# A change to a kernel

A Trainium2 kernel in Tile. Each change is traced through the code before it is run; then its result is given, and at the end why.

## The inputs

The reference program's inputs, by name, type and shape:

~~~text
x: float32 [1, 256, 512]
ctx_2048: float32 [1, 4096, 512]
L0_xattn_wq: float32 [512, 2048]
L0_xattn_wk: float32 [512, 512]
L0_xattn_wv: float32 [512, 512]
L0_xattn_wo: float32 [2048, 512]
L0_xattn_wk_ctx: float32 [512, 512]
L0_xattn_wv_ctx: float32 [512, 512]
L0_xattn_q_norm_w: float32 [128]
L0_xattn_k_norm_w: float32 [128]
L0_attn_W_in: float32 [2320, 512]
L0_attn_conv_w: float32 [1280, 4]
L0_attn_conv_b: float32 [1280]
L0_attn_dt_bias: float32 [16]
L0_attn_A_log: float32 [16]
L0_attn_D: float32 [16]
L0_attn_norm_weight: float32 [1024]
L0_attn_W_out: float32 [512, 1024]
L0_ffn_gate_w: float32 [512, 32]
L0_ffn_wg: float32 [32, 512, 192]
L0_ffn_wu: float32 [32, 512, 192]
L0_ffn_wd: float32 [32, 192, 512]
L0_ffn_sg: float32 [512, 384]
L0_ffn_su: float32 [512, 384]
L0_ffn_sd: float32 [384, 512]
~~~

## The kernel

This version passes the check below. Parts that the changes do not touch are left out, as marked.

~~~python
from contextlib import ExitStack
import numpy as np
import concourse.bass as bass
import concourse.tile as tile
from concourse import mybir
from concourse.ap import dram_disjoint_views
from concourse.masks import make_identity
from concourse._compat import with_exitstack
FP = mybir.dt.float32
U32 = mybir.dt.uint32
I32 = mybir.dt.int32
AF = mybir.ActivationFunctionType
# ... lines 13 to 15 left out
P = 128
L = 256
NT = L // P
DM = 512
KD = DM // P
T = 4096
CK = 512
NC = T // CK
NH = 16
NKV = 4
REP = NH // NKV
HD = 128
HALF = HD // 2
SCALE = 1.0 / float(np.sqrt(HD))
THETA = 10000.0
MASKED = -1.0e30
# ... lines 32 to 45 left out
REST = FE - P
NP = NE // 2
WGU = KD * 2 * FE
NHELD = 5
HEAD = 4
TAIL = 6
ROUNDS = L // P
def rope_tables():
    inv = (1.0 / np.float32(THETA) ** (np.arange(0, HD, 2, dtype=np.float32) / np.float32(HD))).astype(np.float32)
    freqs = np.outer(np.arange(L, dtype=np.float32), inv).astype(np.float32)
    return np.stack([np.cos(freqs), np.sin(freqs)], axis=1).astype(np.float32)
@with_exitstack
def perceiver_layer(ctx: ExitStack, tc: tile.TileContext, a: dict, out: bass.AP):
    nc = tc.nc
    V, S, G, TE = nc.vector, nc.scalar, nc.gpsimd, nc.tensor
# ... lines 61 to 75 stand in the diff
    V.tensor_tensor(nb[:, 0:1], nb[:, 0:1], nb[:, 1:2], ALU.mult)
    small_scores = const.tile([1, 1], I32, name="small_scores")
    V.tensor_scalar(small_scores, nb[:, 0:1], BOUND / float(np.sqrt(HD)), None, ALU.is_le)
    ident = const.tile([P, P], FP, name="ident")
    make_identity(nc, ident)
    ones = const.tile([P, P], FP, name="ones")
# ... lines 82 to 91 stand in the diff
                    pattern=[[1, P]], channel_multiplier=-1)
# ... lines 93 to 104 stand in the diff
        kvp = ctx.enter_context(tc.tile_pool(name="kvp", bufs=2))
        keep = ctx.enter_context(tc.tile_pool(name="keep", bufs=1))
        xn = keep.tile([P, NT, DM], FP, name="xn")
        xT = keep.tile([P, KD, L], FP, name="xT")
        oacc = keep.tile([P, NT, NKV, REP * P], FP, name="oacc")
        lacc = keep.tile([P, NT, NKV, REP * P], FP, name="lacc")
        conv_w = keep.tile([P, XCT, CONV], FP, name="conv_w")
        conv_b = keep.tile([P, XCT], FP, name="conv_b")
        norm_w = keep.tile([P, DIT], FP, name="norm_w")
        dt_bias, a_log, d_bc, ea = (keep.tile([P, SH], FP, name=n) for n in ("dt_bias", "a_log", "d_bc", "ea"))
        i8 = keep.tile([P, NT, 8], U32, name="i8")
        row = keep.tile([P, NT, TOPK], U32, name="row")
        row_y = keep.tile([P, NT, TOPK], U32, name="row_y")
        most = keep.tile([1, 1], FP, name="most")
        crowded = keep.tile([1, 1], I32, name="crowded")
        def carve(tl, *shapes):
            dims = " ".join(f"d{i}" for i in range(len(tl.shape) - 1))
            tl = tl if len(tl.shape) == 2 else tl.rearrange(f"p {dims} -> p ({dims})")
            out, at = [], 0
            for shape in shapes:
                n = int(np.prod(shape))
                v = tl[:, at:at + n]
                at += n
                if len(shape) == 2:
                    v = v.rearrange("p (a b) -> p a b", b=shape[1])
                elif len(shape) == 3:
                    v = v.rearrange("p (a b c) -> p a b c", b=shape[1], c=shape[2])
                out.append(v)
            assert at <= tl.shape[1]
            return out
        def ring(views):
            state = [0]
            def take():
                state[0] += 1
                return views[(state[0] - 1) % len(views)]
            return take
        def wpiece(src, name):
            n = src.shape[1]
            w = wpool.tile([P, KD, 512], FP, tag="w", name=name)
            nc.sync.dma_start(w[:, :, :n], src.rearrange("(k p) n -> p k n", p=P))
            return w
        def power_half(dst, src, scale, eps, n):
            v = small.tile([P, NH], FP, tag="pv", name="pv")
            V.tensor_scalar(v[:, :n], src, scale, eps, ALU.mult, ALU.add)
            G.tensor_tensor(dst, v[:, :n], mhalf[:, :n], ALU.pow)
        def layernorm(t):
            st = small.tile([P, 6], FP, tag="bn", name="bn")
            V.bn_stats(st, x_sb[:, t, :])
            mv = small.tile([P, 2], FP, tag="mv", name="mv")
            V.bn_aggr(mv, st)
            rs = small.tile([P, 1], FP, tag="rs", name="rs")
            power_half(rs, mv[:, 1:2], 1.0, 1e-5, 1)
            V.tensor_scalar(xn[:, t, :], x_sb[:, t, :], mv[:, 0:1], rs, ALU.subtract, ALU.mult)
        def turn_xn(t, tp):
            for k in range(KD):
                TE.transpose(tp[:, k * P:(k + 1) * P], xn[:, t, k * P:(k + 1) * P], ident)
            V.tensor_copy(xT[:, :, t * P:(t + 1) * P], tp.rearrange("p (k n) -> p k n", k=KD))
        def project(ps, lhs, rhs_of):
            for k in range(KD):
                TE.matmul(ps, lhs(k), rhs_of(k), start=(k == 0), stop=(k == KD - 1))
        actx = ctx.enter_context(ExitStack())
        pool = lambda name, bufs, **kw: actx.enter_context(tc.tile_pool(name=name, bufs=bufs, **kw))
# ... lines 167 to 172 left out
        qT = qp.tile([P, NT, NH, P], FP, tag="qT", name="qT")
        aT = qT
        ctx_tiles = {0: ctx0}
        def load_ctx(c):
            ct = ctxp.tile([P, KD, CK], FP, tag="ctx", name="ctx")
            nc.sync.dma_start(ct, a["ctxT"][:, c * CK:(c + 1) * CK].rearrange("(k p) n -> p k n", p=P))
            ctx_tiles[c] = ct
        wk = wpiece(a["wk"], "wk")
        wq = [wpiece(a["wq"][:, 0:512], "wq0")]
        wv = wpiece(a["wv"], "wv")
        wq += [wpiece(a["wq"][:, j * 512:(j + 1) * 512], f"wq{j}") for j in range(1, 4)]
        load_ctx(1)
        def head_rms(raw, r):
            sq = krp.tile([P, REP, HD], FP, tag="sq", name="sq")
            G.tensor_tensor(sq, raw, raw, ALU.mult)
            ss = small.tile([P, REP], FP, tag="ss", name="ss")
# ... lines 189 to 195 stand in the diff
            kv[c + 1] = (kT, v)
            kns = {}
            def key_piece(i):
                ps = ps_mm.tile([P, 512], FP, tag="mm", name="ps_k")
                project(ps, lambda k: ct[:, k, i * P:(i + 1) * P], lambda k: wkc[:, k, :])
                raw = krp.tile([P, NKV, HD], FP, tag="kraw", name="kraw")
                S.copy(raw, ps.rearrange("p (h d) -> p h d", d=HD))
                r = small.tile([P, REP], FP, tag="r", name="r")
                head_rms(raw, r)
                kn = krp.tile([P, NKV, HD], FP, tag="kn", name="kn")
                G.tensor_tensor(kn, raw, r.unsqueeze(2).to_broadcast([P, NKV, HD]), ALU.mult)
                kns[i] = kn
            def key_transpose(i):
                tp = ps_tp.tile([P, NKV, P], FP, tag="tp", name="kTp")
                kn = kns.pop(i)
                for h in range(NKV):
                    TE.transpose(tp[:, h, :], kn[:, h, :], ident)
                S.activation(kT[:, :, i * P:(i + 1) * P], tp, AF.Copy, scale=kw_col)
# ... lines 214 to 258 stand in the diff
            o = norm_rope(ps.rearrange("p (h d) -> p h d", d=HD), t, tb)
            def turn():
                tp = ps_tp.tile([P, REP, P], FP, tag="tp", name="selfT")
                for h in range(REP):
                    TE.transpose(tp[:, h, :], o[:, h, :], ident)
                S.copy(dst, tp)
            return turn
# ... lines 266 to 290 stand in the diff
            e0, e1 = n * per, min((n + 1) * per, ROUNDS * NE)
            nc.sync.dma_start(xg[e0 * P:e1 * P, :].rearrange("(e p) d -> p e d", p=P),
                              xn[:, 0:1, :].to_broadcast([P, e1 - e0, DM]))
            if n == 0:
                for y in (ye, ye2):
                    nc.sync.dma_start(y[(NE - TAIL) * P:, :].rearrange("(e p) d -> p e d", p=P),
                                      xn[:, 0:1, :].to_broadcast([P, TAIL + 1, DM]))
        S.dma_start(conv_w, a["conv_w"])
        S.dma_start(conv_b, a["conv_b"])
        S.dma_start(norm_w, a["norm_weight"])
        for v, name in ((dt_bias, "dt_bias"), (a_log, "A_log"), (d_bc, "D")):
            S.dma_start(v, a[name].partition_broadcast(P))
        wo = [wpiece(a["wo"][j * 512:(j + 1) * 512, :], f"wo{j}") for j in range(4)]
        w_x0, w_x1 = (wpiece(a["W_inT"][:, c0:c0 + 512], f"w_in{c0}") for c0 in (1024, 1536))
        heads4 = lambda g: slice(g * REP, (g + 1) * REP)
        def keys_of(s, t):
            return t + 1 if s == 0 else CK // P
        def bounded_attention(beside):
            pp = pool("pp", 4)
            bq = small.tile([P, 3], FP, tag="bq", name="bq", bufs=1)
            V.tensor_reduce(bq[:, 0:1], qw_bc, AX.X, ALU.max, apply_absolute_value=True)
            V.tensor_reduce(bq[:, 1:2], kw_bc, AX.X, ALU.max, apply_absolute_value=True)
            shift = bq[:, 2:3]
            V.tensor_scalar(shift, bq[:, 0:1], bq[:, 1:2], -float(np.sqrt(HD)), ALU.mult, ALU.mult)
            V.tensor_scalar(shift, shift, BOUND, None, ALU.add)
            outs = {}
            def scores(s, g, t, i):
                kT, _ = kv[s]
                sc = ps_sc.tile([P, REP * P], FP, tag="sc", name="scT")
                TE.matmul(sc, kT[:, g, i * P:(i + 1) * P], qT[:, t, heads4(g), :].rearrange("p h q -> p (h q)"),
                          start=True, stop=True)
                pr = pp.tile([P, REP * P], FP, tag="pr", name="prT")
                S.activation(pr, sc, AF.Exp, bias=shift, scale=SCALE)
                if s == 0 and i == t:
                    p3 = pr.rearrange("p (h q) -> p h q", q=P)
                    V.tensor_tensor(p3, p3, upper.unsqueeze(1).to_broadcast([P, REP, P]), ALU.mult)
# ... lines 327 to 329 left out
                else:
                    V.tensor_tensor(la, la, pr, ALU.add)
                return pr
            def values(s, g, t, i, pr):
                _, v = kv[s]
                n = keys_of(s, t)
                if i == 0:
                    outs[g, t] = ps_o.tile([P, REP * P], FP, tag="o", name="oT")
                TE.matmul(outs[g, t], v[:, i, g * HD:(g + 1) * HD], pr, start=(i == 0), stop=(i == n - 1))
                if i == n - 1:
                    ov = oacc[:, t, g, :]
                    if s == 0:
                        V.tensor_copy(ov, outs.pop((g, t)))
                    else:
                        V.tensor_tensor(ov, outs.pop((g, t)), ov, ALU.add)
                    if s == NC:
                        ps = ps_sc.tile([P, REP * P], FP, tag="sc", name="ps_l")
                        TE.matmul(ps, ones, lacc[:, t, g, :], start=True, stop=True)
                        rl = lacc[:, t, g, :]
                        V.reciprocal(rl, ps)
                        V.tensor_tensor(aT[:, t, heads4(g), :].rearrange("p h q -> p (h q)"), ov, rl, ALU.mult)
            pending = []
            for s in range(NC + 1):
                if s < NC:
                    steps = [(s, g, t, i) for g in range(NKV) for t in range(NT) for i in range(keys_of(s, t))]
                else:
                    steps = [(s, g, t, i) for t in range(NT) for g in range(NKV) for i in range(keys_of(s, t))]
                extra = []
                if 0 < s < NC:
                    extra = context_steps(s)
                    if s + 1 < NC:
                        extra.append(lambda: load_ctx(s + 1))
# ... lines 362 to 367 stand in the diff
                    if s < NC:
                        while done < len(extra) * (n + 1) // len(steps):
                            extra[done]()
                            done += 1
                    elif n > len(steps) // NT + 1:
                        for f in beside():
                            f()
            for p in pending:
                values(*p)
        def general_attention():
# ... lines 378 to 388 stand in the diff
                            f()
                        clear(s - 1)
                        if s + 1 < NC:
                            load_ctx(s + 1)
                    kT, v = kv[s]
                    st = {k: stp.tile([P, NU], FP, tag=k, name=f"g{k}") for k in ("m", "neg", "l", "corr", "sum")}
                    stats[s] = st
                    for t in range(NT):
                        nk = keys_of(s, t)
                        width = nk * P
                        for hp in range(NH // 2):
                            i0 = t * NH + hp * 2
                            cols = slice(i0, i0 + 2)
                            g = hp * 2 // REP
                            sc = ps_s2.tile([P, 2, CK], FP, tag="sc2", name="sc")
                            for j in range(2):
                                TE.matmul(sc[:, j, :width], qT[:, t, hp * 2 + j, :], kT[:, g, :width],
                                          start=True, stop=True)
                            if s == 0:
                                V.tensor_tensor(sc[:, :, width - P:width], sc[:, :, width - P:width],
                                                cmask.unsqueeze(1).to_broadcast([P, 2, P]), ALU.add)
                                V.tensor_reduce(st["m"][:, cols], sc[:, :, :width], AX.X, ALU.max)
                            else:
                                mx = small.tile([P, 2], FP, tag="mx", name="mx")
                                V.tensor_reduce(mx, sc[:, :, :width], AX.X, ALU.max)
                                V.tensor_tensor(st["m"][:, cols], stats[s - 1]["m"][:, cols], mx, ALU.max)
                            V.tensor_scalar(st["neg"][:, cols], st["m"][:, cols], -SCALE, None, ALU.mult)
# ... lines 416 to 420 left out
                            if s > 0:
                                d = small.tile([P, 2], FP, tag="d", name="d")
                                V.tensor_tensor(d, stats[s - 1]["m"][:, cols], st["m"][:, cols], ALU.subtract)
                                S.activation(st["corr"][:, cols], d, AF.Exp, scale=SCALE)
                            pts = []
                            for j in range(2):
                                tp = ps_tp.tile([P, CK // P, P], FP, tag="tp", name="pT")
# ... lines 428 to 430 left out
                                (V.tensor_copy if j == 0 else S.copy)(pt[:, :nk, :], tp[:, :nk, :])
                                pts.append(pt)
                            pv = ps_mm.tile([P, 2, HD], FP, tag="mm", name="pv")
                            for j in range(2):
                                for i in range(nk):
                                    TE.matmul(pv[:, j, :], pts[j][:, i, :], v[:, i, g * HD:(g + 1) * HD],
# ... lines 437 to 439 left out
                            else:
                                for j in range(2):
                                    oj = o_sb[:, t, hp * 2 + j, :]
                                    V.scalar_tensor_tensor(oj, oj, st["corr"][:, i0 + j:i0 + j + 1], pv[:, j, :],
                                                           ALU.mult, ALU.add)
                    if s == 0:
                        V.tensor_copy(st["l"], st["sum"])
                    else:
                        V.tensor_tensor(st["l"], stats[s - 1]["l"], st["corr"], ALU.mult)
                        V.tensor_tensor(st["l"], st["l"], st["sum"], ALU.add)
                rl = stp.tile([P, NU], FP, tag="corr", name="grl")
                V.reciprocal(rl, stats[NC]["l"])
                for t in range(NT):
                    for hq in range(NH // 4):
                        i0 = t * NH + hq * 4
                        ov = o_sb[:, t, hq * 4:hq * 4 + 4, :]
                        V.tensor_tensor(ov, ov, rl[:, i0:i0 + 4].unsqueeze(2).to_broadcast([P, 4, HD]), ALU.mult)
# ... lines 457 to 459 left out
                        S.copy(aT[:, t, hq * 4:hq * 4 + 4, :], tp)
        ps_o = pool("ps_oT", 2, space=PSUM) if bounded else None
        m = {}
        banks = ring([(ps_mm, "mm")])
# ... lines 464 to 466 left out
        def mamba_memory():
            m["lm"], = carve(ctxp.tile([P, KD, CK], FP, tag="ctx", name="lm"), (SH, P))
            m["w_bcd"] = ctxp.tile([P, KD, CK], FP, tag="ctx", name="w_bcd")
            nc.sync.dma_start(m["w_bcd"][:, :, 0:272], a["W_inT"][:, 2048:2320].rearrange("(k p) n -> p k n", p=P))
            m["ru"] = ring([krp.tile([P, REP, HD], FP, tag="sq", name="ru") for _ in range(2)])
            off = [krp.tile([P, REP, HD], FP, tag="kn", name="off") for _ in range(2)]
            m["off"] = ring([o.rearrange("p h d -> p (h d)") for o in off])
            gu = krp.tile([P, REP, HD], FP, tag="kraw", name="gu")
            m["sh"] = krp.tile([P, REP, HD], FP, tag="kraw", name="sh").rearrange("p h d -> p (h d)")
            for t, (tag, shape) in enumerate((("kT", [P, NKV, CK]), ("v", [P, CK // P, NKV * HD]))):
                tl = kvp.tile(shape, FP, tag=tag, name=f"xc{t}")
                names = ("vdt", "nab", "u", "z", "z2", "ser", "dt", "dA", "acs", "tot", "decay", "e1")
                m["xc", t], *sm = carve(tl, (XCT, P), *[(SH,)] * len(names))
                m.update({(n, t): v for n, v in zip(names, sm)})
                m["gu", t] = gu[:, t, :]
                m["kv", t] = tl
            m["xraw"], = carve(lacc[:, 0], (XCT, P + CONV - 1))
            m["zs"] = wvc.rearrange("p (t k) n -> p t (k n)", t=NT)
            m["xt"] = wkc.rearrange("p (t k) n -> p t (k n)", t=NT)
            m["xdt"] = ctx0.rearrange("p (t k) n -> p t (k n)", t=NT)
            m["xdd"], m["s0"], m["y", 0], m["yT", 0] = carve(qT, (DI,), (DI,), (DI,), (DIT, P))
            m["y", 1], m["yT", 1] = carve(qT, (DI,), (DIT, P))
            G.memset(m["xraw"][:, :, 0:CONV - 1], 0.0)
            S.activation(ea, a_log, AF.Exp)
        heads = lambda ap: ap.rearrange("p (h e) -> p h e", e=SP)
        tok = lambda t: slice(t * P, (t + 1) * P)
        def project_out(t):
            def piece(j):
                if j == 0:
                    m["ps_o", t] = bank("ps_o")
                for h in range(4 * j, 4 * j + 4):
                    TE.matmul(m["ps_o", t], aT[:, t, h, :], wo[j][:, h % 4, :], start=(h == 0), stop=(h == NH - 1))
                if j == 3:
                    V.tensor_tensor(x_sb[:, t, :], m["ps_o", t], x_sb[:, t, :], ALU.add)
                    layernorm(t)
            return [lambda j=j: piece(j) for j in range(4)]
        def steps_of(t):
            vdt, nab, u, z, z2, ser, dt, dA, acs = (m[n, t] for n in ("vdt", "nab", "u", "z", "z2", "ser", "dt", "dA", "acs"))
            def product():
# ... lines 506 to 508 left out
                V.tensor_tensor(vdt, ps[:, 0:SH], dt_bias, ALU.add)
# ... lines 510 to 512 left out
            def series():
                V.tensor_scalar(z, u, 2.0, None, ALU.add)
# ... lines 515 to 518 left out
                for d in (13, 11, 9, 7, 5, 3):
                    V.scalar_tensor_tensor(ser, ser, 1.0 / d, z2, ALU.add, ALU.mult)
                V.scalar_tensor_tensor(ser, ser, 1.0, z, ALU.add, ALU.mult)
                V.tensor_scalar(vdt, vdt, 0.0, None, ALU.max)
                V.scalar_tensor_tensor(dt, ser, 2.0, vdt, ALU.mult, ALU.add)
                V.scalar_tensor_tensor(dA, dt, -1.0, ea, ALU.mult, ALU.mult)
            def sums():
# ... lines 526 to 530 left out
                if t == 0:
                    V.tensor_tensor(m["decay", 0], ps[:, SH:2 * SH], acs, ALU.subtract)
# ... lines 533 to 536 left out
        def decays(t):
            def piece(q):
                ru = m["ru"]()
                dA = m["dA", t]
                G.tensor_tensor(ru, upper.unsqueeze(1).to_broadcast([P, 4, P]),
                                dA[:, q * 4:q * 4 + 4].unsqueeze(2).to_broadcast([P, 4, P]), ALU.mult)
# ... lines 543 to 545 left out
                for h in range(4):
                    hh = q * 4 + h
                    V.tensor_scalar(lm[:, hh, :], pb[:, h * P:(h + 1) * P], m["acs", t][:, hh:hh + 1], 0.0,
                                    ALU.subtract, ALU.min)
                S.activation(lm[:, q * 4:q * 4 + 4, :], lm[:, q * 4:q * 4 + 4, :], AF.Exp)
            return [lambda q=q: piece(q) for q in range(4)]
        def channels(t):
            xc, xraw = m["xc", t], m["xraw"]
            def piece(ct):
                w, c0 = ((w_x0, ct * P) if ct < 4 else (w_x1, (ct - 4) * P) if ct < 8 else (m["w_bcd"], (ct - 8) * P))
                ps = bank("ps_xbc")[:, 0:P]
                project(ps, lambda k: w[:, k, c0:c0 + P], lambda k: xT[:, k, tok(t)])
                xb = xraw[:, ct, :]
                y = xc[:, ct, :]
                S.copy(xb[:, CONV - 1:], ps)
                S.activation(y, ps, AF.Identity, bias=conv_b[:, ct:ct + 1], scale=conv_w[:, ct, CONV - 1:CONV])
# ... lines 562 to 568 stand in the diff
                        V.scalar_tensor_tensor(y, xb[:, j:j + P], w, y, ALU.mult, ALU.add)
            def active():
                S.activation(xc, xc, AF.Silu)
                if t + 1 < NT:
                    G.tensor_copy(xraw[:, :, 0:CONV - 1], xraw[:, :, P:P + CONV - 1])
            return [lambda ct=ct: piece(ct) for ct in range(XCT)], active
        def gates(t):
            def piece(j):
                ps = bank("ps_z")
                project(ps, lambda k: xT[:, k, tok(t)], lambda k: w_z[j][:, k, :])
                S.activation(m["zs"][:, t, j * 512:(j + 1) * 512], ps, AF.Silu)
            return [lambda j=j: piece(j) for j in range(2)]
        def tokens_back(t):
            xc, xt, xdt = m["xc", t], m["xt"][:, t, :], m["xdt"][:, t, :]
            def piece(q):
# ... lines 584 to 586 left out
                cols = slice(q * 512, (q + 1) * 512)
                S.copy(xt[:, cols], tp)
                V.tensor_tensor(heads(xdt[:, cols]), heads(xt[:, cols]),
                                m["dt", t][:, q * 8:q * 8 + 8].unsqueeze(2).to_broadcast([P, 8, SP]), ALU.mult)
            return [lambda q=q: piece(q) for q in range(2)]
        def mixing(t):
            def piece():
# ... lines 594 to 596 left out
                for q in range(4):
                    lq = m["lm"][:, q * 4:q * 4 + 4, :]
                    (V if q % 2 else G).tensor_tensor(lq, lq, m["gu", t].unsqueeze(1).to_broadcast([P, 4, P]), ALU.mult)
            return piece
        def within(t):
            def piece(j):
                m["py", t, j] = py = ps_o.tile([P, REP * P], FP, tag="o", name="ps_yd")
# ... lines 604 to 607 left out
        def state():
# ... lines 609 to 612 left out
            for j in range(2):
                cols = slice(j * 512, (j + 1) * 512)
                G.tensor_tensor(heads(m["xdd"][:, cols]), heads(m["xdt"][:, 0, cols]),
                                m["decay", 0][:, j * 8:j * 8 + 8].unsqueeze(2).to_broadcast([P, 8, SP]), ALU.mult)
                ps = bank("ps_s0")
                TE.matmul(ps, b0, m["xdd"][:, cols], start=True, stop=True)
                S.copy(m["s0"][:, cols], ps)
        def carried(t):
            def piece(j):
                cols = slice(j * 512, (j + 1) * 512)
                po = bank("ps_off")
                TE.matmul(po, m["xc", t][:, XCT - 1, :], m["s0"][:, cols], start=True, stop=True)
                m["off", t, j] = off = m["off"]()
                V.tensor_tensor(heads(off), heads(po),
                                m["e1", t][:, j * 8:j * 8 + 8].unsqueeze(2).to_broadcast([P, 8, SP]), ALU.mult)
            return [lambda j=j: piece(j) for j in range(2)]
        def assemble(t):
            y, zs = m["y", t], m["zs"][:, t, :]
            for j in range(2):
                cols = slice(j * 512, (j + 1) * 512)
                G.tensor_tensor(heads(y[:, cols]), heads(m["xt"][:, t, cols]),
                                d_bc[:, j * 8:j * 8 + 8].unsqueeze(2).to_broadcast([P, 8, SP]), ALU.mult)
                if t > 0:
                    G.tensor_tensor(y[:, cols], y[:, cols], m["off", t, j], ALU.add)
            for j in range(2):
                cols = slice(j * 512, (j + 1) * 512)
                V.tensor_tensor(y[:, cols], m["py", t, j], y[:, cols], ALU.add)
                V.tensor_tensor(y[:, cols], y[:, cols], zs[:, cols], ALU.mult)
            ss = small.tile([P, 1], FP, tag="ssy", name="ssy")
            S.activation(m["xdt"][:, t, :], y, AF.Square, accum_out=ss)
            m["ry", t] = ry = small.tile([P, 1], FP, tag="ry", name="ry")
            power_half(ry, ss, 1.0 / DI, 1e-5, 1)
        def turn_y(t):
            y, yT = m["y", t], m["yT", t]
            for q in range(2):
# ... lines 648 to 650 left out
                V.tensor_tensor(yT[:, q * 4:q * 4 + 4, :], tp.rearrange("p (i n) -> p i n", n=P),
                                norm_w[:, q * 4:q * 4 + 4].unsqueeze(2).to_broadcast([P, 4, P]), ALU.mult)
        def mamba_out(t):
# ... lines 654 to 656 left out
            V.scalar_tensor_tensor(x_sb[:, t, :], ps, m["ry", t], x_sb[:, t, :], ALU.mult, ALU.add)
            layernorm(t)
        def routing_memory():
            r = carve(lacc[:, 1], (P,), (P,), (NE,), (NT, NE), (NT, NE), (NT, NE), (NT, NE), (NT, NE), (NT, 8), (NT, 8),
                      (NT, TOPK), (NT, TOPK), (NT,), (NT * TOPK, NE), (FT, L))
            names = ("iota", "before", "first", "gate", "ev", "mask", "rank", "dst", "m8", "idx", "rowf", "w8", "den", "hot", "act")
            m.update(zip(names, r))
            m["hot"] = m["hot"].rearrange("p (t k) e -> p t k e", t=NT)
            G.iota(m["iota"], pattern=[[1, P]], base=0, channel_multiplier=0, allow_small_or_imprecise_dtypes=True)
            V.tensor_scalar(m["first"], m["iota"][:, 0:NE], float(P), None, ALU.mult)
            V.tensor_tensor(m["before"], upper, ident, ALU.subtract)
        def route(t):
# ... lines 669 to 674 left out
            V.tensor_tensor(ev, ev, sc, ALU.add)
            S.activation(sc, sc, AF.Exp)
            S.activation(ev, ev, AF.Exp)
            V.tensor_scalar(ev, ev, 1.0, None, ALU.add)
# ... lines 679 to 683 left out
            V.tensor_tensor(m["hot"][:, t], m["iota"][:, 0:NE].unsqueeze(1).to_broadcast([P, TOPK, NE]),
                            m["idx"][:, t, 0:TOPK].unsqueeze(2).to_broadcast([P, TOPK, NE]), ALU.is_equal)
            V.tensor_reduce(m["mask"][:, t, :], m["hot"][:, t].rearrange("p k e -> p e k"), AX.X, ALU.add)
        def scatter(t):
            for k in range(TOPK):
                G.indirect_dma_start(
                    out=xg_rows[t * TOPK + k], in_=xn[:, t, :], in_offset=None,
                    out_offset=bass.IndirectOffsetOnAxis(ap=row[:, t, k:k + 1], axis=0))
        def rows_of(t):
# ... lines 693 to 698 left out
            V.tensor_scalar(dst, rank, float(P), float((NE - 1) * P), ALU.is_ge, ALU.mult)
            V.tensor_tensor(dst, dst, rank, ALU.add)
            V.tensor_tensor(dst, dst, m["first"], ALU.add)
            V.tensor_tensor(hot, hot, dst.unsqueeze(1).to_broadcast([P, TOPK, NE]), ALU.mult)
            V.tensor_reduce(m["rowf"][:, t, :], hot, AX.X, ALU.add)
# ... lines 704 to 708 left out
        def shares():
# ... lines 710 to 714 left out
            V.tensor_reduce(m["den"], m["m8"][:, :, 0:TOPK], AX.X, ALU.add)
            V.tensor_scalar(m["den"], m["den"], 1e-20, None, ALU.add)
            V.reciprocal(m["den"], m["den"])
            V.tensor_tensor(m["w8"], m["m8"][:, :, 0:TOPK], m["den"].unsqueeze(2).to_broadcast([P, NT, TOPK]), ALU.mult)
        def shared_hidden(t):
# ... lines 720 to 726 left out
            def turn():
                tp = bank("ps_sh")[:, 0:FSH].rearrange("p (j n) -> p j n", n=P)
                for j in range(FT):
                    TE.transpose(tp[:, j, :], m["sh"][:, j * P:(j + 1) * P], ident)
                S.copy(m["act"][:, :, tok(t)], tp)
            return product, turn
        def shared_down(t):
# ... lines 734 to 736 left out
            V.tensor_tensor(x_sb[:, t, :], ps, x_sb[:, t, :], ALU.add)
# ... lines 738 to 742 left out
        def load_into(*tiles):
            for tl in tiles:
                slots.append(carve(tl, (WGU,))[0])
                load_piece(len(slots) - 1)
        run = lambda fs: [f() for f in fs]
# ... lines 748 to 759 left out
        if bounded:
            bounded_attention(beside)
            banks = ring([(ps_mm, "mm"), (ps_sc, "sc"), (ps_mm, "mm"), (ps_sc, "sc"), (ps_tp, "tp"), (ps_sc, "sc")])
# ... lines 763 to 765 left out
        for fs in plan:
            run(fs)
        out1 = project_out(1)
        product, series, sums = steps_of(1)
        chans, silu = zip(*(channels(t) for t in range(NT)))
# ... lines 771 to 779 left out
        sgu, = carve(oacc, (KD, 2, FSH))
        nc.sync.dma_start(sgu, a["sgu"].rearrange("(k p) b n -> p k b n", p=P))
        sd, gw = carve(kv[NC][0], (FT, DM), (KD, NE))
# ... lines 783 to 812 left out
        product, turn = shared_hidden(0)
# ... lines 814 to 816 left out
        load_into(wvc, wkc, ctx0)
        load_into(*w_out)
        pick, = carve(m["kv", 1], (NT * HEAD, P))
        pick = pick.rearrange("p (t e) r -> p t e r", t=NT)
        picked, = carve(m["kv", 0], (KD, HEAD, P))
        turn()
        shared_down(0)
        route(1)
        product, turn = shared_hidden(1)
# ... lines 826 to 831 left out
        turn()
        shared_down(1)
        actx.close()
        def gather(src, rows, t, *rings):
            got = []
            for k in range(TOPK):
                pool, tag = rings[k % len(rings)]
                yk = pool.tile([P, DM], FP, tag=tag, name="yk")
                G.indirect_dma_start(out=yk, out_offset=None, in_=src,
                                     in_offset=bass.IndirectOffsetOnAxis(ap=rows[:, t, k:k + 1], axis=0))
                got.append(yk)
            return got
        def add(got, t):
            for k, yk in enumerate(got):
                V.scalar_tensor_tensor(x_sb[:, t, :], yk, m["w8"][:, t, k:k + 1], x_sb[:, t, :], ALU.mult, ALU.add)
        class Rounds:
            def __init__(self, ctx, weights):
                pool = lambda name, bufs, **kw: ctx.enter_context(tc.tile_pool(name=name, bufs=bufs, **kw))
# ... lines 850 to 859 left out
            def turn(self, n):
                for i in range(2):
                    tp = self.ps_x.tile([P, KD, P], FP, tag="x", name="xgTp")
                    src = self.rows.pop((n, i))
                    for k in range(KD):
                        TE.transpose(tp[:, k, :], src[:, k * P:(k + 1) * P], ident)
                    self.xgT[n, i] = self.e4.tile([P, KD, P], FP, tag="xgT", name="xgT")
                    V.tensor_copy(self.xgT[n, i], tp)
            def gate_up(self, n):
                hid = self.hid[n] = self.e2.tile([P, 2 * FE], FP, tag="hid", name="hid")
                for i in range(2):
                    ps = self.ps_gu.tile([P, 2 * FE], FP, tag="gu", name="ps_egu")
                    xT = self.xgT.pop((n, i))
                    w = self.weights[3 * n + i].rearrange("p (k n) -> p k n", k=KD)
# ... lines 874 to 879 left out
            def turn_hidden(self, n):
                tp = self.ps_t.tile([P, 3, P], FP, tag="t", name="hidTp")
                h = self.hid.pop(n)
# ... lines 883 to 885 left out
                S.copy(self.hidT[n], tp)
            def spread_hidden(self, n, by):
                h = self.hid.pop(n)
# ... lines 889 to 893 left out
                S.copy(hs[:, 0:2, :], whole)
                for i in range(2):
                    TE.matmul(rest[:, i, :], h[:, 2 * P:3 * P], by[i], start=True, stop=True)
                for i in range(2):
                    half = slice(i * REST, (i + 1) * REST)
                    V.tensor_copy(hs[half, 2, :], rest[half, i, :])
            def down_into(self, n, total, first, last):
                wd = self.weights[3 * n + 2].rearrange("p (j n) -> p j n", j=3)
                h = self.hidT.pop(n)
# ... lines 903 to 906 left out
            def down(self, n, to):
                wd = self.weights[3 * n + 2].rearrange("p (j n) -> p j n", j=3)
                h = self.hidT.pop(n)
# ... lines 910 to 912 left out
                for i in range(2):
                    half = slice(i * REST, (i + 1) * REST)
                    TE.matmul(ps[i], h[half, 2, :], wd[half, 2, :], start=False, stop=True)
                for i in range(2):
                    y = self.e4.tile([P, DM], FP, tag="y", name="y_sb")
                    S.copy(y, ps[i])
                    r0 = (2 * n + i) * P
                    nc.scalar.dma_start(to[r0:r0 + P, :], y)
        with ExitStack() as rctx:
            main = Rounds(rctx, slots_of)
            yp = rctx.enter_context(tc.tile_pool(name="yp", bufs=3))
            load_into(yp.tile([P, WGU], FP, tag="wp", name="wp", bufs=1), sgu[:, 0:2], sgu[:, 2:4], sd)
            for k in range(KD):
# ... lines 926 to 929 left out
                (S.copy if k % 2 else V.tensor_copy)(picked[:, k], ps.rearrange("p (e r) -> p e r", r=P))
# ... lines 931 to 933 left out
            V.tensor_scalar(idx[:, :, 0:TOPK], idx[:, :, 0:TOPK], float(NE - TAIL), float(NE * P), ALU.is_ge, ALU.mult)
            V.tensor_tensor(rowf, rowf, idx[:, :, 0:TOPK], ALU.add)
            V.tensor_scalar(rowf, rowf, float(NE * P), None, ALU.min)
            V.tensor_copy(row_y, rowf)
            spread, = carve(m["kv", 0], (TAIL, L))
            def weights_back():
                V.tensor_tensor(sc, sc, mask, ALU.mult)
                V.tensor_tensor(sc, sc, m["den"].unsqueeze(2).to_broadcast([P, NT, NE]), ALU.mult)
# ... lines 942 to 952 left out
            for n in range(NP):
# ... lines 954 to 956 left out
                if n == LAST + 1:
                    add(got, 0)
                    got = gather(ye, row_y, 1, r_y, r_x, r_y, r_x, r_x, r_k)
                if n == LAST + 2:
                    add(got, 1)
                if FIRST <= n + 2 < NP:
                    main.fetch(n + 2)
                if FIRST <= n + 1 < NP:
                    main.turn(n + 1)
# ... lines 966 to 984 left out
            def finish(t):
                V.tensor_tensor(x_sb[:, t, :], total[t], x_sb[:, t, :], ALU.add)
# ... lines 987 to 992 left out
            with arms.Else():
# ... lines 994 to 996 left out
                for n in range(NP):
# ... lines 998 to 1001 left out
                    main.turn(n)
# ... lines 1003 to 1005 left out
                rowf = small.tile([P, NT, TOPK], FP, tag="rf", name="again_rowf", bufs=1)
                row2f = small.tile([P, NT, TOPK], FP, tag="r2f", name="row2f", bufs=1)
                row2 = small.tile([P, NT, TOPK], U32, tag="r2", name="row2", bufs=1)
                V.tensor_copy(rowf, row)
                V.tensor_scalar(row2f, rowf, float(NE * P), float(2 * NE * P), ALU.is_lt, ALU.mult)
                V.tensor_tensor(row2f, row2f, rowf, ALU.add)
                V.tensor_scalar(row2f, row2f, float(-NE * P), float(NE * P), ALU.add, ALU.min)
                V.tensor_copy(row2, row2f)
                for t in range(NT):
                    add(gather(ye2, row2, t, (main.e4, "xg")), t)
# ... lines 1016 to 1023 left out
def expert_pairs(wg, wu, wd):
    gu = np.concatenate([wg, wu], axis=2).reshape(NP, 2, KD, P, 2 * FE).transpose(0, 1, 3, 2, 4)
# ... lines 1026 to 1028 left out
    down = np.concatenate([first, rest], axis=2)
    return np.ascontiguousarray(np.concatenate([gu.reshape(NP, 2, P, WGU), down.reshape(NP, 1, P, WGU)], axis=1))
def host_layout(i):
    c = np.ascontiguousarray
    f = {k: np.asarray(v) for k, v in i.items()}
    xa, ma, fa = "L0_xattn_", "L0_attn_", "L0_ffn_"
    d = {
        "x": c(f["x"][0]),
        "ctxT": c(f["ctx_2048"][0].T),
        "rope": rope_tables(),
        "W_inT": c(f[ma + "W_in"].T),
        "W_outT": c(f[ma + "W_out"].T),
        "conv_w": c(f[ma + "conv_w"].reshape(XCT, P, CONV).transpose(1, 0, 2)),
        "conv_b": c(f[ma + "conv_b"].reshape(XCT, P).T),
        "norm_weight": c(f[ma + "norm_weight"].reshape(DIT, P).T),
# ... lines 1044 to 1050 stand in the diff
def kernel(**inputs):
    import concourse.bacc as bacc
    from concourse.bass_utils import run_bass_kernel_spmd
    arrays = {f"in_{k}_dram": v for k, v in host_layout(inputs).items()}
    nc = bacc.Bacc("TRN2", target_bir_lowering=False, num_devices=1)
    aps = {k[3:-5]: nc.dram_tensor(k, v.shape, mybir.dt.from_np(v.dtype), kind="ExternalInput").ap()
           for k, v in arrays.items()}
    out = nc.dram_tensor("out_0_dram", (L, DM), FP, kind="ExternalOutput").ap()
    with tile.TileContext(nc) as tc:
        perceiver_layer(tc, aps, out)
    r = run_bass_kernel_spmd(nc, [arrays], core_ids=[0])
    return r.results[0]["out_0_dram"].reshape(1, L, DM)
~~~

## The check

Each version is built for the chip and then run in the instruction-level simulator with its race detector on. The run must end, and the outputs must be finite and agree with the reference within bounds. A version can fail by a data race, a semaphore race, a deadlock, NaN or inf, wrong values, a read of memory that it has not written, or a refusal by the build. The simulator fills memory that was never written with NaN and refuses most reads of bytes that still belong to an earlier tile. Tile gives a tile its slot at its first write; tiles of one tag take their slots in the order in which the code first writes them, while other ready work may be reordered; a deadlock over slots is found when the kernel is built. The race detector takes semaphore waits and drains, with what follows from them, as order. Queue order serves between TensorE's matmuls and transposes, except in the row-tile case below; on another engine it does not order a compute instruction's write after an earlier compute instruction's read, whatever the distance. It also counts as data races, when nothing orders them, two engines on one PSUM bank and 32-partition quadrant, reads included; two matmuls from different row tiles of one tiling mode into one bank and quadrant; and two Pool instructions in which different Q7 cores both read or both write the same 16 partitions, the cores being counted from each operand's start partition. A wait on an engine's compute instruction covers its earlier compute instructions. Most reads of SBUF or PSUM bytes last written under another tensor's name are refused, padding included.

## Change 1, to the kernel above

~~~diff
--- before.py
+++ after.py
@@ -61,15 +61,20 @@
     early = ctx.enter_context(tc.tile_pool(name="early", bufs=1))
     const = ctx.enter_context(tc.tile_pool(name="const", bufs=1))
     nw = const.tile([1, 2, HD], FP, name="nw")
-    S.dma_start(nw[:, 0, :], a["q_norm_w"].unsqueeze(0))
-    S.dma_start(nw[:, 1, :], a["k_norm_w"].unsqueeze(0))
+    S.dma_start(nw, a["norm_ws"].unsqueeze(0))
     x_sb = const.tile([P, NT, DM], FP, name="x_sb")
     wkc = early.tile([P, KD, 512], FP, name="wkc")
     wvc = early.tile([P, KD, 512], FP, name="wvc")
     ctx0 = early.tile([P, KD, CK], FP, name="ctx0")
+    def load_ctx0(i, n):
+        cols = slice(i * P, (i + n) * P)
+        nc.sync.dma_start(ctx0[:, :, cols], a["ctxT"][:, cols].rearrange("(k p) n -> p k n", p=P))
+    load_ctx0(0, 1)
+    for k in range(0, KD, 2):
+        nc.sync.dma_start(wkc[:, k:k + 2, :], a["wk_ctx"][k * P:(k + 2) * P, :].rearrange("(k p) n -> p k n", p=P))
+    load_ctx0(1, 1)
     nc.sync.dma_start(x_sb, a["x"].rearrange("(t p) d -> p t d", p=P))
-    nc.sync.dma_start(wkc, a["wk_ctx"].rearrange("(k p) n -> p k n", p=P))
-    nc.sync.dma_start(ctx0, a["ctxT"][:, 0:CK].rearrange("(k p) n -> p k n", p=P))
+    load_ctx0(2, 2)
     nc.sync.dma_start(wvc, a["wv_ctx"].rearrange("(k p) n -> p k n", p=P))
     nb = const.tile([1, 2], FP, name="nb")
     V.tensor_reduce(nb, nw, AX.X, ALU.max, apply_absolute_value=True)
@@ -82,10 +87,6 @@
     G.memset(ones, 1.0)
     mhalf = const.tile([P, NH], FP, name="mhalf")
     G.memset(mhalf, -0.5)
-    cmask = const.tile([P, P], FP, name="cmask")
-    G.memset(cmask, 0.0)
-    G.affine_select(out=cmask, in_=cmask, compare_op=ALU.is_ge, fill=MASKED, base=0,
-                    pattern=[[-1, P]], channel_multiplier=1)
     upper = const.tile([P, P], FP, name="upper")
     G.memset(upper, 1.0)
     G.affine_select(out=upper, in_=upper, compare_op=ALU.is_ge, fill=0.0, base=0,
@@ -93,12 +94,13 @@
     xg = tc.dram_tile((ROUNDS * NE * P, DM), FP, name="xg")
     ye = tc.dram_tile(((NE + 1) * P, DM), FP, name="ye")
     ye2 = tc.dram_tile(((NE + 1) * P, DM), FP, name="ye2")
-    qw_bc = const.tile([P, HD], FP, name="qw_bc")
-    S.dma_start(qw_bc, a["q_norm_w"].partition_broadcast(P))
-    kw_bc = const.tile([P, HD], FP, name="kw_bc")
-    S.dma_start(kw_bc, a["k_norm_w"].partition_broadcast(P))
+    rope = const.tile([P, NT, 2, HALF], FP, name="rope")
+    S.dma_start(rope, a["rope"].rearrange("(t p) c h -> p t c h", p=P))
+    w_bc = const.tile([P, 2, HD], FP, name="w_bc")
+    S.dma_start(w_bc, a["norm_ws"].partition_broadcast(P))
+    qw_bc, kw_bc = w_bc[:, 0, :], w_bc[:, 1, :]
     kw_col = const.tile([P, 1], FP, name="kw_col")
-    S.dma_start(kw_col, a["k_norm_w"].unsqueeze(1))
+    S.dma_start(kw_col, a["norm_ws"][1, :].unsqueeze(1))
     def layer(ctx, bounded):
         small = ctx.enter_context(tc.tile_pool(name="small", bufs=4))
         wpool = ctx.enter_context(tc.tile_pool(name="wpool", bufs=6))
@@ -189,7 +191,7 @@
             V.tensor_reduce(ss, sq, AX.X, ALU.add)
             power_half(r, ss, 1.0 / HD, 1e-6, REP)
         kv = {}
-        def context_steps(c):
+        def context_pieces(c):
             ct = ctx_tiles.pop(c)
             kT = kvp.tile([P, NKV, CK], FP, tag="kT", name="kT")
             v = kvp.tile([P, CK // P, NKV * HD], FP, tag="v", name="v")
@@ -214,45 +216,43 @@
             def value_piece(i):
                 ps = ps_mm.tile([P, 512], FP, tag="mm", name="ps_v")
                 project(ps, lambda k: ct[:, k, i * P:(i + 1) * P], lambda k: wvc[:, k, :])
-                V.tensor_copy(v[:, i, :], ps)
-            steps = []
-            for i in range(CK // P):
-                steps += [lambda i=i: key_piece(i), lambda i=i: value_piece(i), lambda i=i: key_transpose(i)]
-            return steps
-        rope, tab_q, tab_k = carve(oacc, (NT, 2, HALF), (4, NT, HALF), (4, NT, HALF))
-        S.dma_start(rope, a["rope"].rearrange("(t p) c h -> p t c h", p=P))
+                (S.copy if c == 0 else V.tensor_copy)(v[:, i, :], ps)
+            return [[lambda i=i, f=f: f(i) for i in range(CK // P)] for f in (key_piece, value_piece, key_transpose)]
+        def context_steps(c):
+            return [f for fs in zip(*context_pieces(c)) for f in fs]
+        tab_q, tab_k = carve(oacc, (2, NT, HD), (2, NT, HD))
         room = carve(lacc, *[(REP, HD)] * 8)
-        take_qn, take_ro, take_ru = ring(room[0:2]), ring(room[2:6]), ring(room[6:8])
-        for tb, w in ((tab_q, qw_bc), (tab_k, kw_bc)):
-            for i, (cs, half) in enumerate(((0, 0), (1, 1), (0, 1), (1, 0))):
-                wb = w[:, half * HALF:(half + 1) * HALF].unsqueeze(1).to_broadcast([P, NT, HALF])
-                G.tensor_tensor(tb[:, i], rope[:, :, cs, :], wb, ALU.mult)
+        take_ro, take_ru = ring([room[i] for i in (0, 1, 4, 5, 7)]), ring([room[i] for i in (2, 6, 3)])
+        def rope_table(tb, w):
+            half = lambda i: slice(i * HALF, (i + 1) * HALF)
+            wb = [w[:, half(i)].unsqueeze(1).to_broadcast([P, NT, HALF]) for i in range(2)]
+            for i in range(2):
+                V.tensor_tensor(tb[:, 0, :, half(i)], rope[:, :, 0, :], wb[i], ALU.mult)
+                V.scalar_tensor_tensor(tb[:, 1, :, half(i)], rope[:, :, 1, :], 2.0 * i - 1.0, wb[1 - i], ALU.mult, ALU.mult)
         def norm_rope(ps, t, tb):
             raw = krp.tile([P, REP, HD], FP, tag="kraw", name="raw")
             S.copy(raw, ps)
             r = small.tile([P, REP], FP, tag="r", name="r")
             head_rms(raw, r)
-            qn = take_qn()
-            V.tensor_tensor(qn, raw, r.unsqueeze(2).to_broadcast([P, REP, HD]), ALU.mult)
-            q1, q2 = qn[:, :, 0:HALF], qn[:, :, HALF:HD]
-            c1, s2, c2, s1 = (tb[:, i, t, :].unsqueeze(1).to_broadcast([P, REP, HALF]) for i in range(4))
+            cs, sn = (tb[:, i, t, :].unsqueeze(1).to_broadcast([P, REP, HD]) for i in range(2))
             o, u = take_ro(), take_ru()
-            V.tensor_tensor(o[:, :, 0:HALF], q1, c1, ALU.mult)
-            G.tensor_tensor(u[:, :, 0:HALF], q2, s2, ALU.mult)
-            V.tensor_tensor(o[:, :, HALF:HD], q2, c2, ALU.mult)
-            G.tensor_tensor(u[:, :, HALF:HD], q1, s1, ALU.mult)
-            V.tensor_tensor(o[:, :, 0:HALF], o[:, :, 0:HALF], u[:, :, 0:HALF], ALU.subtract)
-            V.tensor_tensor(o[:, :, HALF:HD], o[:, :, HALF:HD], u[:, :, HALF:HD], ALU.add)
+            V.tensor_tensor(o, raw, cs, ALU.mult)
+            V.tensor_tensor(u[:, :, 0:HALF], raw[:, :, HALF:HD], sn[:, :, 0:HALF], ALU.mult)
+            V.tensor_tensor(u[:, :, HALF:HD], raw[:, :, 0:HALF], sn[:, :, HALF:HD], ALU.mult)
+            V.tensor_tensor(o, o, u, ALU.add)
+            G.tensor_tensor(o, o, r.unsqueeze(2).to_broadcast([P, REP, HD]), ALU.mult)
             return o
         kT0 = kvp.tile([P, NKV, CK], FP, tag="kT", name="kT0")
         v0 = kvp.tile([P, CK // P, NKV * HD], FP, tag="v", name="v0")
         kv[0] = (kT0, v0)
-        extra = context_steps(0)
-        extra.pop(0)()
-        extra.pop(0)()
+        ctx_k, ctx_v, ctx_t = context_pieces(0)
+        for i in range(3):
+            ctx_k[i]()
         for t in range(NT):
             layernorm(t)
             turn_xn(t, ps_sc.tile([P, 512], FP, tag="sc", name="lnT"))
+        rope_table(tab_k, kw_bc)
+        rope_table(tab_q, qw_bc)
         def self_block(t, w, tb, dst):
             ps = ps_mm.tile([P, 512], FP, tag="mm", name="ps_self")
             project(ps, lambda k: xT[:, k, t * P:(t + 1) * P], lambda k: w[:, k, :])
@@ -266,25 +266,22 @@
         def self_value(t):
             ps = ps_mm.tile([P, 512], FP, tag="mm", name="ps_v0")
             project(ps, lambda k: xT[:, k, t * P:(t + 1) * P], lambda k: wv[:, k, :])
-            V.tensor_copy(v0[:, t, :], ps)
-        work = [lambda t=t: self_block(t, wk, tab_k, kT0[:, :, t * P:(t + 1) * P]) for t in range(NT)]
-        work += [lambda t=t: self_value(t) for t in range(NT)]
-        work += [lambda j=j, t=t: self_block(t, wq[j], tab_q, qT[:, t, REP * j:REP * (j + 1), :])
-                 for j in range(4) for t in range(NT)]
-        late = []
-        for f in work:
-            late.append(f())
-            if extra:
-                extra.pop(0)()
-            if len(late) > 2:
-                turn = late.pop(0)
+            S.copy(v0[:, t, :], ps)
+        k_of = lambda t: self_block(t, wk, tab_k, kT0[:, :, t * P:(t + 1) * P])
+        q_of = lambda j, t: self_block(t, wq[j], tab_q, qT[:, t, REP * j:REP * (j + 1), :])
+        q = [[lambda j=j, t=t: q_of(j, t) for t in range(NT)] for j in range(4)]
+        turns = ctx_t[0:3]
+        def last_key():
+            ctx_k[3]()
+            return ctx_t[3]
+        for f in (ctx_v[0], lambda: k_of(0), lambda: k_of(1), last_key, *q[0], ctx_v[1], lambda: self_value(0), *q[1],
+                  lambda: self_value(1), *q[2], ctx_v[2], *q[3], ctx_v[3]):
+            turns.append(f())
+            while len(turns) > 2:
+                turn = turns.pop(0)
                 if turn:
                     turn()
-        for f in extra:
-            f()
-        for turn in late:
-            if turn:
-                turn()
+        turns = [turn for turn in turns if turn]
         G.memset(xn[:, 0, :], 0.0)
         def clear(n):
             per = -(-ROUNDS * NE // (NC - 1))
@@ -362,6 +359,9 @@
                     extra.append(lambda: clear(s - 1))
                 done = 0
                 for n, st in enumerate(steps):
+                    if s == 0 and n == 3:
+                        for turn in turns:
+                            turn()
                     pending.append((*st, scores(*st)))
                     if len(pending) > 2:
                         values(*pending.pop(0))
@@ -378,11 +378,17 @@
             with ExitStack() as gctx:
                 stp = gctx.enter_context(tc.tile_pool(name="gstp", bufs=2))
                 ps_s2 = gctx.enter_context(tc.tile_pool(name="ps_s2", bufs=1, space=PSUM))
+                cmask = stp.tile([P, P], FP, tag="cmask", name="cmask", bufs=1)
+                G.memset(cmask, 0.0)
+                G.affine_select(out=cmask, in_=cmask, compare_op=ALU.is_ge, fill=MASKED, base=0,
+                                pattern=[[-1, P]], channel_multiplier=1)
                 room = carve(lacc, (2, CK), (2, CK), *[(CK // P, P)] * 3)
                 take_pr, take_pt = ring(room[0:2]), ring(room[2:5])
                 o_sb = oacc.rearrange("p t g (h d) -> p t (g h) d", d=HD)
                 NU = NT * NH
                 stats = {}
+                for turn in turns:
+                    turn()
                 for s in range(NC + 1):
                     if 0 < s < NC:
                         for f in context_steps(s):
@@ -562,7 +568,7 @@
                 for j in range(CONV - 1):
                     w = conv_w[:, ct, j:j + 1]
                     if ct % 4 == 3:
-                        tap = small.tile([P, P], FP, tag="tap", name="tap", bufs=3)
+                        tap = small.tile([P, P], FP, tag="tap", name="tap", bufs=2)
                         S.activation(tap, xb[:, j:j + P], AF.Copy, scale=w)
                         G.tensor_tensor(y, y, tap, ALU.add)
                     else:
@@ -1044,7 +1050,8 @@
         "sgu": c(np.stack([f[fa + "sg"], f[fa + "su"]], axis=1)),
         "pairs": expert_pairs(f[fa + "wg"], f[fa + "wu"], f[fa + "wd"]),
     }
-    d.update({k: c(f[xa + k]) for k in ("wq", "wk", "wv", "wo", "wk_ctx", "wv_ctx", "q_norm_w", "k_norm_w")})
+    d.update({k: c(f[xa + k]) for k in ("wq", "wk", "wv", "wo", "wk_ctx", "wv_ctx")})
+    d["norm_ws"] = c(np.stack([f[xa + "q_norm_w"], f[xa + "k_norm_w"]]))
     d.update({k: c(f[ma + k]) for k in ("dt_bias", "A_log", "D")})
     d.update({k: c(f[fa + k]) for k in ("gate_w", "sd")})
     return d
~~~

### Trace

1. The diff, hunk by hunk.
- Head: `nw` gets one DMA from `norm_ws`; `ctx0` is loaded in three column pieces, `wkc` in two k pieces.
- `cmask` leaves `const`.
- `rope` and `w_bc` enter `const`; `qw_bc` and `kw_bc` become views; `kw_col` reads row 1 of `norm_ws`.
- `context_steps` splits off `context_pieces`; c = 0 values leave PSUM by ScalarE.
- Rope tables are two per weight, in `oacc`; `norm_rope` multiplies by `r` last; the rings over `lacc` change.
- The work list is reordered, with `turns` left for attention.
- Bounded attention runs `turns` at s = 0, n = 3; general attention runs them first and makes `cmask`.
- `tap` goes from 3 bufs to 2. The host stacks `norm_ws`.

2. Head loads. `load_ctx0(0, 1)` writes columns 0:128, `(1, 1)` 128:256, `(2, 2)` 256:512, so all 512 are covered. `wkc[:, k:k + 2, :]` for k = 0 and 2 takes rows 0:256 and 256:512, each as [128, 2, 512]. Every byte of both tiles is written under its own name. Readers come later in the code, and Tile puts the DMA waits on them.

3. Weights. `np.stack` gives [2, 128]. `unsqueeze(0)` is [1, 2, 128], the shape of `nw`, and the reduction yields two maxima as before. `partition_broadcast(P)` on two dims should give [128, 2, 128], and `w_bc` has that shape. Order is q then k: `w_bc[:, 0, :]` is q, `[:, 1, :]` is k. `[1, :]` then `unsqueeze(1)` is the k column [128, 1]. Consistent.

4. Does `cmask` still have its reader? The printed user is general attention, `cmask.unsqueeze(1).to_broadcast([P, 2, P])`, inside the same `with` that now makes the tile. Memset and select precede it. Some lines are left out, but no printed line elsewhere names it.

5. Space. `const` gains `rope`, 2*2*64*4 = 1024 bytes; `w_bc` at 1024 replaces two tiles of 512; `cmask` leaves with 512. `small` loses one `tap` of 512. Net growth is 0. The general arm adds 512 for its own `cmask`, and there `pp`, 4*2048 bytes, is not opened. No growth that matters.

6. Table values. `carve(oacc, (2, NT, HD), (2, NT, HD))` takes 512 + 512 floats. For i = 0, plane 0 first half is cos*w1, and plane 1 first half is sin*(2*0-1)*w2 = -sin*w2. For i = 1: cos*w2 and +sin*w1. In `norm_rope`, `u` first half is raw2*(-sin*w2), second half raw1*(sin*w1); `o` is raw*cos*w. The sum gives x1*c - x2*s and x2*c + x1*s, then times r per head and token. Since r is common to both halves of a head, moving it last is only a rounding change. Values hold.

7. Operands. All new VectorE inputs are SBUF at partition 0, since `S.copy(raw, ps)` moves PSUM out first. The GpSimd multiply has `o` and `r`, both SBUF. In-place `o` has the same shape in and out, and each Q7 core reads and writes its own 16 partitions. `S.copy(v0...)` and `S.copy(v...)` read PSUM on ScalarE and write SBUF. Legal.

8. The work list by hand. Start: [t0, t1, t2]. `ctx_v[0]` appends None: t0, t1 run, leaving [t2, None]. k0: t2 runs. k1: None goes, [k0, k1]. `last_key`: k0 runs, [k1, t3]. q00: k1 runs. q01: t3 runs, [q00, q01]. `ctx_v[1]`: q00. `self_value(0)`: q01, [None, None]. q10, q11: the Nones go. `self_value(1)`: q10. q20: q11. q21: None. `ctx_v[2]`: q20. q30: q21. q31: None. `ctx_v[3]`: q30 runs, leaving [q31, None]. After the filter one turn remains, q31. All four ctx transposes have run, as have all ctx values and both self values, so `kv[0]` and `kv[1]` are complete.

9. Can an `o` be overwritten before its turn is emitted? The ring has five views, and by the list above at most three blocks await a turn. Tile tracks the WAR on the `lacc` bytes once the turn is in the code. The `u` ring of three is read by the add of the same call. Views 0,1,4,5,7 and 2,6,3 are disjoint. No overwrite.

10. The left turn reads `o` inside attention, where `lacc` is also the sum buffer. Is its view destroyed by then? `take_ro` calls: k0, k1, then eight q blocks, so q31 is call 10, index 9 mod 5 = 4, room 7. Room 7 is flat 3584:4096, that is `lacc[:, 1, 3, :]`. At s = 0 the steps are (g0,t0,0), (g0,t1,0), (g0,t1,1), (g1,t0,0)...; three per g, so (g3,t1) first comes at n = 10. The turn is emitted at n = 3. Steps 0 to 2 touch rooms 0 and 4 only. Lines 327 to 329 are left out, but `la` goes with (t, g) as the later read `lacc[:, t, g, :]` shows. Room 7 survives.

11. Is the result there for its reader? The turn writes `qT[:, 1, 12:16, :]`, which `scores` reads at g = 3, t = 1, n = 10. The write at n = 3 precedes it. In general attention the turns run before the s loop, so every `qT` read follows, and `room` there ends at 2048 + 3*512 = 3584, short of room 7.

12. Tables against `oacc`. They occupy flat 0:1024, t = 0, g = 0 and 1. The last table reader is q31's `norm_rope`, emitted before attention. `V.tensor_copy(ov, ...)` and `o_sb` writes come later and carry the WAR. Closed by code order with Tile's tracking.

13. Deadlock over `kn`. Three key pieces come before any transpose. The bufs of `krp` are in left-out lines, but `off` keeps two `kn` tiles live, so at least two exist. With two, kn2 waits for kn0's release, which is transpose 0. That needs kn0, `ident` and the first `tp` tile; no earlier `tp` tile stands before it. Transpose 0 does not depend on kn2, so it is ready work that may go ahead. kn3 waits for transpose 1, in the same way. `tp` order is t0, t1, t2, k0, k1, t3; t2 needs kn2, which needs t0 only. raw2 is released by kn2's write, and later `kraw`, `mm` tiles wait on that chain. No cycle.

14. Other tags. `r` has 4 bufs, each freed by its own multiply. `tap` with 2: ScalarE writes, GpSimd reads at once, so a third waits only for the first read. `kT` and `v`: two tiles and two slots at c = 0; the third is first written at s = 1, after all s = 0 readers of `kT0` in the code. `w` tiles for `wo` follow the last `wq` use.

15. Later contexts: `zip(*context_pieces(c))` flattens to key_i, value_i, transpose_i, the former order. PSUM banks are handed by tile, so the deferred turn's `tp` shares no bank with `sc`.

16. Weighing. No fault stands. The riskiest new access is the q31 turn reading `lacc` room 7 during bounded attention, closed by the ring order `(0, 1, 4, 5, 7)` with `if s == 0 and n == 3`. Remaining doubt lies in unseen `krp` bufs and the two-dim broadcast. The forecast is a pass.

Verdict before the run: it passes the check (chance of passing: 87 in 100).

### Result

The version passed the check. It also gave the right result on a Trainium2 chip.

## Why change 1 passed

A near version produced NaN or inf:

~~~text
NonfiniteError: dt.float32@scT_718_set:[[512, 128], [1, 512]]_acted has 31674 nonfinite elements, 48.3306884765625%
~~~

From that version to this one:

~~~diff
--- before.py
+++ after.py
@@ -88,8 +88,4 @@
     mhalf = const.tile([P, NH], FP, name="mhalf")
     G.memset(mhalf, -0.5)
-    cmask = const.tile([P, P], FP, name="cmask")
-    G.memset(cmask, 0.0)
-    G.affine_select(out=cmask, in_=cmask, compare_op=ALU.is_ge, fill=MASKED, base=0,
-                    pattern=[[-1, P]], channel_multiplier=1)
     upper = const.tile([P, P], FP, name="upper")
     G.memset(upper, 1.0)
@@ -99,4 +95,6 @@
     ye = tc.dram_tile(((NE + 1) * P, DM), FP, name="ye")
     ye2 = tc.dram_tile(((NE + 1) * P, DM), FP, name="ye2")
+    rope = const.tile([P, NT, 2, HALF], FP, name="rope")
+    S.dma_start(rope, a["rope"].rearrange("(t p) c h -> p t c h", p=P))
     w_bc = const.tile([P, 2, HD], FP, name="w_bc")
     S.dma_start(w_bc, a["norm_ws"].partition_broadcast(P))
@@ -223,8 +221,7 @@
         def context_steps(c):
             return [f for fs in zip(*context_pieces(c)) for f in fs]
-        rope, tab_q, tab_k = carve(oacc, (NT, 2, HALF), (2, NT, HD), (2, NT, HD))
-        S.dma_start(rope, a["rope"].rearrange("(t p) c h -> p t c h", p=P))
+        tab_q, tab_k = carve(oacc, (2, NT, HD), (2, NT, HD))
         room = carve(lacc, *[(REP, HD)] * 8)
-        take_ro, take_ru = ring(room[0:5]), ring(room[5:8])
+        take_ro, take_ru = ring([room[i] for i in (0, 1, 4, 5, 7)]), ring([room[i] for i in (2, 6, 3)])
         def rope_table(tb, w):
             half = lambda i: slice(i * HALF, (i + 1) * HALF)
@@ -382,4 +379,8 @@
                 stp = gctx.enter_context(tc.tile_pool(name="gstp", bufs=2))
                 ps_s2 = gctx.enter_context(tc.tile_pool(name="ps_s2", bufs=1, space=PSUM))
+                cmask = stp.tile([P, P], FP, tag="cmask", name="cmask", bufs=1)
+                G.memset(cmask, 0.0)
+                G.affine_select(out=cmask, in_=cmask, compare_op=ALU.is_ge, fill=MASKED, base=0,
+                                pattern=[[-1, P]], channel_multiplier=1)
                 room = carve(lacc, (2, CK), (2, CK), *[(CK // P, P)] * 3)
                 take_pr, take_pt = ring(room[0:2]), ring(room[2:5])
@@ -568,5 +569,5 @@
                     w = conv_w[:, ct, j:j + 1]
                     if ct % 4 == 3:
-                        tap = small.tile([P, P], FP, tag="tap", name="tap", bufs=3)
+                        tap = small.tile([P, P], FP, tag="tap", name="tap", bufs=2)
                         S.activation(tap, xb[:, j:j + P], AF.Copy, scale=w)
                         G.tensor_tensor(y, y, tap, ALU.add)
~~~

The easiest break is the query block left over for attention. `turns` still holds the last block's turn, emitted at `if s == 0 and n == 3`, while `lacc` is already taking softmax sums. That block is the tenth `take_ro()` call, index 9 mod 5 = 4.

With `ring([room[i] for i in (0, 1, 4, 5, 7)])` that is room 7, `lacc[:, 1, 3, :]`, whose first sum comes at n = 10.

The near version had `ring(room[0:5])`, so index 4 is room 4, `lacc[:, 1, 0, :]`. Steps n = 1 and n = 2, both g = 0, t = 1, accumulate `pr` there before the turn is emitted. Tile follows the code order, so the turn transposes exponential sums into `qT[:, 1, 12:16, :]`.

Scores of group 3, token block 1 then take sums as queries, and the exponential likely overflows. The message fits: an `scT` tile with 31674 of 65536 elements nonfinite. It does not name the group or the overwritten view. The line that first writes a sum is left out, but `V.tensor_tensor(la, la, pr, ALU.add)` shows the accumulation.

The rule comes from the code: one buffer carved twice, with a deferred reader.

The trace in hindsight. The forecast was right. Step 10 decided it: "index 9 mod 5 = 4, room 7", with only rooms 0 and 4 touched before n = 3. Recounted, the ring order, the twelve s = 0 steps and the n = 10 first touch all hold. Step 10 rested partly on the left-out lines that form `la`, and step 13 on unseen `krp` bufs. The pass, in the simulator and on a chip, settles the doubts over `krp` and the two-dimensional broadcast.

To carry over. When work that reads a scratch view is deferred past the point where the same buffer is reused, compute which ring entry the last call takes, and check that no step emitted before the deferred read writes that range.
